# Placement of the early low-rank products in the TensorE step loop, and the form of the down-projection helper with its closing steps

A Trainium2 kernel in raw Bass, reviewed for correctness before it was run.

## The reference

~~~python
import numpy as np
import jax
import jax.numpy as jnp
def _softmax(x, axis=-1):
    return jax.nn.softmax(x, axis=axis)
def _gelu(x):
    return jax.nn.gelu(x, approximate=True)
def _silu(x):
    return jax.nn.silu(x)
def _sigmoid(x):
    return jax.nn.sigmoid(x)
def _layernorm(x, axis=-1, eps=1e-05):
    m = jnp.mean(x, axis=axis, keepdims=True)
    v = jnp.var(x, axis=axis, keepdims=True)
    return (x - m) / jnp.sqrt(v + eps)
def _scatter_add(tgt, idx, src, axis=0):
    return tgt.at[idx].add(src)
def _segment_sum(src, seg, n):
    return jax.ops.segment_sum(src, seg, n)
kernel_name = 'mk_adaln_ffn_d1_seqx_r4_67fd82'
def setup_inputs(seed: int=0):
    np.random.seed(seed)
    _w = jnp.asarray
    def _rec_inputs():
        import jax
        import jax.numpy as jnp
        _rk = jax.random.key(seed)
        x = -0.0003929 + 0.9999 * jax.random.normal(jax.random.fold_in(_rk, 1), (2, 1024, 256), jnp.float32)
        _lenS = 1024 - jax.random.randint(jax.random.fold_in(_rk, 7), (2,), 0, max(1, 1024 // 4) + 1, jnp.int32)
        _lenS2 = 1024 - jax.random.randint(jax.random.fold_in(_rk, 8), (2,), 0, max(1, 1024 // 4) + 1, jnp.int32)
        itok_B_0_7 = jax.random.randint(jax.random.fold_in(_rk, 11), (2,), 0, 8, jnp.int32)
        return (x, itok_B_0_7)
    x, itok_B_0_7 = _rec_inputs()
    def _L0_cond_setup():
        import jax, jax.numpy as jnp
        import numpy as np
        B, S, D, F = (32, 128, 256, 1024)
        R_COMMON, R_DOMAIN, E = (16, 16, 8)
        ALPHA = 2.0
        def _expert_lora(x, expert_ids, Wa, Wb):
            Ab = Wa[expert_ids]
            Bb = Wb[expert_ids]
            low = jnp.einsum('bsd,brd->bsr', x, Ab)
            return ALPHA * jnp.einsum('bsr,bor->bso', low, Bb)
        key = jax.random.key(seed)
        ks = jax.random.split(key, 12)
        sd = lambda k, shape: jax.random.normal(k, shape, dtype=jnp.float32) * (1.0 / np.sqrt(shape[-1]))
        return {'hidden_states': jax.random.normal(ks[0], (B, S, D), dtype=jnp.float32), 'expert_ids': jax.random.randint(ks[1], (B,), 0, E, dtype=jnp.int32), 'wi': sd(ks[2], (F, D)), 'wo': sd(ks[3], (D, F)), 'common_wi_a': sd(ks[4], (R_COMMON, D)), 'common_wi_b': sd(ks[5], (F, R_COMMON)), 'common_wo_a': sd(ks[6], (R_COMMON, F)), 'common_wo_b': sd(ks[7], (D, R_COMMON)), 'experts_wi_a': sd(ks[8], (E, R_DOMAIN, D)), 'experts_wi_b': sd(ks[9], (F, R_DOMAIN)) * jnp.ones((E, 1, 1)) * 0.0 + sd(ks[9], (E, F, R_DOMAIN)), 'experts_wo_a': sd(ks[10], (E, R_DOMAIN, F)), 'experts_wo_b': sd(ks[11], (E, D, R_DOMAIN))}
    _L0_cond_all = _L0_cond_setup()
    _L0_cond_in = {k: v for k, v in _L0_cond_all.items() if k in ('wi', 'wo', 'common_wi_a', 'common_wi_b', 'common_wo_a', 'common_wo_b', 'experts_wi_a', 'experts_wi_b', 'experts_wo_a', 'experts_wo_b')}
    del _L0_cond_all
    def _L0_ffn_setup():
        import jax, jax.numpy as jnp
        import numpy as np
        B, T, H = (8, 512, 256)
        F = 1024
        E = 8
        TOP_K = 2
        key = jax.random.key(seed)
        ks = jax.random.split(key, 6)
        s_h = 1.0 / np.sqrt(H)
        s_f = 1.0 / np.sqrt(F)
        return {'hidden_states': jax.random.normal(ks[0], (B, T, H), dtype=jnp.float32), 'gate_w': jax.random.uniform(ks[1], (H, E), minval=-s_h, maxval=s_h, dtype=jnp.float32), 'w1': jax.random.uniform(ks[2], (E, H, F), minval=-s_h, maxval=s_h, dtype=jnp.float32), 'b1': jax.random.uniform(ks[3], (E, F), minval=-s_h, maxval=s_h, dtype=jnp.float32), 'w2': jax.random.uniform(ks[4], (E, F, H), minval=-s_f, maxval=s_f, dtype=jnp.float32), 'b2': jax.random.uniform(ks[5], (E, H), minval=-s_f, maxval=s_f, dtype=jnp.float32)}
    _L0_ffn_all = _L0_ffn_setup()
    _L0_ffn_in = {k: v for k, v in _L0_ffn_all.items() if k in ('gate_w', 'w1', 'b1', 'w2', 'b2')}
    del _L0_ffn_all
    return {'x': x, 'itok_B_0_7': itok_B_0_7, 'L0_cond_wi': _L0_cond_in['wi'], 'L0_cond_wo': _L0_cond_in['wo'], 'L0_cond_common_wi_a': _L0_cond_in['common_wi_a'], 'L0_cond_common_wi_b': _L0_cond_in['common_wi_b'], 'L0_cond_common_wo_a': _L0_cond_in['common_wo_a'], 'L0_cond_common_wo_b': _L0_cond_in['common_wo_b'], 'L0_cond_experts_wi_a': _L0_cond_in['experts_wi_a'], 'L0_cond_experts_wi_b': _L0_cond_in['experts_wi_b'], 'L0_cond_experts_wo_a': _L0_cond_in['experts_wo_a'], 'L0_cond_experts_wo_b': _L0_cond_in['experts_wo_b'], 'L0_ffn_gate_w': _L0_ffn_in['gate_w'], 'L0_ffn_w1': _L0_ffn_in['w1'], 'L0_ffn_b1': _L0_ffn_in['b1'], 'L0_ffn_w2': _L0_ffn_in['w2'], 'L0_ffn_b2': _L0_ffn_in['b2']}
def reference(x, itok_B_0_7, L0_cond_wi, L0_cond_wo, L0_cond_common_wi_a, L0_cond_common_wi_b, L0_cond_common_wo_a, L0_cond_common_wo_b, L0_cond_experts_wi_a, L0_cond_experts_wi_b, L0_cond_experts_wo_a, L0_cond_experts_wo_b, L0_ffn_gate_w, L0_ffn_w1, L0_ffn_b1, L0_ffn_w2, L0_ffn_b2):
    import jax
    import jax.numpy as jnp
    def _L0_cond_ref(hidden_states, expert_ids, wi, wo, common_wi_a, common_wi_b, common_wo_a, common_wo_b, experts_wi_a, experts_wi_b, experts_wo_a, experts_wo_b):
        import jax, jax.numpy as jnp
        import numpy as np
        B, S, D, F = (32, 128, 256, 1024)
        R_COMMON, R_DOMAIN, E = (16, 16, 8)
        ALPHA = 2.0
        def _expert_lora(x, expert_ids, Wa, Wb):
            Ab = Wa[expert_ids]
            Bb = Wb[expert_ids]
            low = jnp.einsum('bsd,brd->bsr', x, Ab)
            return ALPHA * jnp.einsum('bsr,bor->bso', low, Bb)
        x = hidden_states
        hidden_i = jnp.einsum('bsd,fd->bsf', x, wi)
        hidden_i += ALPHA * jnp.einsum('bsr,fr->bsf', jnp.einsum('bsd,rd->bsr', x, common_wi_a), common_wi_b)
        hidden_i += _expert_lora(x, expert_ids, experts_wi_a, experts_wi_b)
        hidden_i = jax.nn.relu(hidden_i)
        hidden_o = jnp.einsum('bsf,df->bsd', hidden_i, wo)
        hidden_o += ALPHA * jnp.einsum('bsr,dr->bsd', jnp.einsum('bsf,rf->bsr', hidden_i, common_wo_a), common_wo_b)
        hidden_o += _expert_lora(hidden_i, expert_ids, experts_wo_a, experts_wo_b)
        return hidden_o
    def _L0_ffn_ref(hidden_states, gate_w, w1, b1, w2, b2):
        import jax, jax.numpy as jnp
        import numpy as np
        B, T, H = (8, 512, 256)
        F = 1024
        E = 8
        TOP_K = 2
        b, t, h = hidden_states.shape
        seq_rep = hidden_states.mean(axis=1)
        router_logits = seq_rep @ gate_w
        probs = jax.nn.softmax(router_logits.astype(jnp.float32), axis=-1)
        top_w, top_i = jax.lax.top_k(probs, TOP_K)
        top_w = top_w / top_w.sum(axis=-1, keepdims=True)
        top_w = top_w.astype(hidden_states.dtype)
        combine = jnp.zeros((b, E), dtype=hidden_states.dtype)
        combine = combine.at[jnp.arange(b)[:, None], top_i].set(top_w)
        out = jnp.zeros_like(hidden_states)
        for e in range(E):
            hmid = jax.nn.gelu(jnp.einsum('bth,hf->btf', hidden_states, w1[e]) + b1[e], approximate=False)
            y = jnp.einsum('btf,fh->bth', hmid, w2[e]) + b2[e]
            out = out + combine[:, e][:, None, None] * y
        return out
    x = x + _L0_ffn_ref(_L0_cond_ref(x, itok_B_0_7, L0_cond_wi, L0_cond_wo, L0_cond_common_wi_a, L0_cond_common_wi_b, L0_cond_common_wo_a, L0_cond_common_wo_b, L0_cond_experts_wi_a, L0_cond_experts_wi_b, L0_cond_experts_wo_a, L0_cond_experts_wo_b), L0_ffn_gate_w, L0_ffn_w1, L0_ffn_b1, L0_ffn_w2, L0_ffn_b2)
    return x
_drawn_inputs = setup_inputs
def setup_inputs(seed=0):
    import zlib
    import numpy as np
    out = dict(_drawn_inputs(seed))
    spreads = {}
    factors = {'L0_ffn_b1': 7.306, 'L0_ffn_b2': 6.188}
    for name, (base, spread) in spreads.items():
        noise = np.random.default_rng([zlib.crc32(name.encode()), seed]).standard_normal(out[name].shape)
        drawn = base * np.exp(spread * noise) if base else spread * noise
        out[name] = jnp.asarray(drawn.astype(out[name].dtype))
    for name, factor in factors.items():
        out[name] = (out[name] * factor).astype(out[name].dtype)
    return out
~~~

## The kernel before

This version passed the check below.

~~~python
from contextlib import ExitStack
import concourse.bass as bass
from concourse import mybir
F32 = mybir.dt.float32
F32R = mybir.dt.float32r
BF16 = mybir.dt.bfloat16
I32 = mybir.dt.int32
ALU = mybir.AluOpType
ACT = mybir.ActivationFunctionType
AX_X = mybir.AxisListType.X
P = 128
TOK = 512
LAG = 2
NH = LAG + 1
ALPHA = 2.0
TOP_K = 2
def build(nc, ids, xT, wiT, woT, lora, gate, w1, w2, b12, outT):
    D, NTOK = xT.shape
    F = wiT.shape[1]
    E = w1.shape[0]
    NB = ids.shape[1]
    KD = D // P
    FB = F // P
    CH = NTOK // NB // TOK
    NCH = NB * CH
    WCOL = 2 * KD * F
    DOWN = KD * F
    QCOL = WCOL // 4
    NQ = 4
    LR = lora.shape[1]
    G = LR // 3
    LCOL = lora.shape[2]
    assert QCOL == F and KD == 2 and FB == 8 and NB == 2 and CH == 2 and D == 2 * P
    N_COND = NCH * FB
    N_STEP = N_COND + NCH * TOP_K * FB
    def step_info(s):
        if s < N_COND:
            g, f = divmod(s, FB)
            return g, g, g // CH, 0, f, f == 0, f == FB - 1
        g, i = divmod(s - N_COND, TOP_K * FB)
        k, f = divmod(i, FB)
        return NCH + g, g, g // CH, k, f, i == 0, i == TOP_K * FB - 1
    def last_step(g):
        return FB * (g + 1) - 1 if g < NCH else N_COND + TOP_K * FB * (g - NCH + 1) - 1
    EXPERT_REGION = {(0, 0): 2, (0, 1): 0, (1, 0): 1, (1, 1): 2}
    REGION_FREE = {(0, 0): 0, (0, 1): last_step(CH - 1) + 1, (1, 0): N_COND,
                   (1, 1): last_step(NCH + CH - 1) - FB + 1}
    def region(s):
        _, _, b, k, _, _, _ = step_info(s)
        return b if s < N_COND else EXPERT_REGION[b, k]
    def up_piece(b, kd, f0, width):
        return b, kd * F + f0, width
    def down_piece(b, i):
        return b, DOWN + i * TOK, TOK
    Q, H = F // 4, F // 2
    PIECES = [up_piece(0, 0, 0, Q), up_piece(0, 1, 0, Q), up_piece(0, 0, Q, Q), up_piece(0, 1, Q, Q),
              down_piece(0, 0), up_piece(0, 0, H, H), up_piece(0, 1, H, H),
              down_piece(0, 1), down_piece(0, 2), down_piece(0, 3)]
    ROW0 = len(PIECES)
    PIECES += [up_piece(1, 0, 0, H), up_piece(1, 1, 0, H), up_piece(1, 0, H, H), up_piece(1, 1, H, H)]
    PIECES += [down_piece(1, i) for i in range(4)]
    SPARE = 2 * KD
    PIECE_BANK = [0, 1, 2, 3, SPARE, 2, 3, SPARE, 2, 3] + [SPARE] * (len(PIECES) - ROW0)
    def pieces_until(b, col, width):
        return max(n for n, (pb, at, w) in enumerate(PIECES) if pb == b and at < col + width and col < at + w) + 1
    def piece_before(n):
        return max((m for m in range(n) if PIECE_BANK[m] == PIECE_BANK[n]), default=None)
    UP_A, UP_B, DOWN_B, DOWN_A = 0, D, D + F, 2 * D + F
    LOTS = [[("A", UP_A, D), ("B", UP_B, Q)], [("B", UP_B + Q, H - Q)],
            [("B", DOWN_B, D), ("A", DOWN_A, Q)], [("B", UP_B + H, F - H)], [("A", DOWN_A + Q, F - Q)]]
    VECTOR_LOTS = (0, 1)
    def lot_cols(i):
        return slice(LOTS[i][0][1], LOTS[i][-1][1] + LOTS[i][-1][2])
    def lots_of(n):
        _, at, w = PIECES[n]
        if at < DOWN:
            a, b = (UP_A, D), (UP_B + at % F, w)
        else:
            a, b = (DOWN_A + (at - DOWN) // D * P, w // D * P), (DOWN_B, D)
        return [i for i, lot in enumerate(LOTS)
                if any(x < at + w and at < x + y for _, at, w in lot for x, y in (a, b))]
    X_AT = {2: 1, 12: 2, 18: 3}
    LORA_AT = {3: 0, 4: 1, 5: 2, 6: 3, 7: 4}
    PIECES_AT = {1: [5, 6], 2: [7], 3: [8], 4: [9]}
    PIECES_AT.update({s: [n] for s, n in zip((7, 8, 9, 10, 11, 13, 14, 15), range(ROW0, len(PIECES)))})
    EARLY_PRODUCTS = 4
    PRODUCTS_AT = {**PIECES_AT, 0: [4, 5, 6], 1: []}
    ROUTE_AT = {last_step(CH - 1) + 4: 0, last_step(NCH - 1) + 4: 1}
    QUARTER_AT = dict(zip((23, 25, 27, 29, 31, 33, 35, 37,
                           40, 42, 44, 46, 58, 60, 62, 64), range(NB * TOP_K * NQ)))
    DRAIN_AT = {last_step(g) + LAG: g for g in range(2 * NCH - 1)}
    NSUM = 3
    WARM_UP = 14
    with ExitStack() as ctx:
        def sb(name, shape, dt=F32):
            return ctx.enter_context(nc.sbuf_tensor(name, shape, dt))
        def sem(name):
            return ctx.enter_context(nc.semaphore(name))
        hid_ps = ctx.enter_context(nc.psum_tensor("hid_ps", [P, NH, TOK], F32))
        out_ps = ctx.enter_context(nc.psum_tensor("out_ps", [P, 2 * KD, TOK], F32))
        spare_ps = ctx.enter_context(nc.psum_tensor("spare_ps", [P, TOK], F32))
        x_sb = sb("x_sb", [P, KD, NTOK])
        act_hi = sb("act_hi", [P, NCH, KD, TOK], F32R)
        act_lo = sb("act_lo", [P, NCH, KD, TOK], F32R)
        w_hi = sb("w_hi", [P, 3, WCOL], F32R)
        w_lo = sb("w_lo", [P, 3, WCOL], F32R)
        stage = sb("stage", [P, NQ, QCOL])
        stage_cols = stage[:, :, :].rearrange("p q c -> p (q c)")
        w_sum = sb("w_sum", [P, NSUM, TOK])
        lora_raw = sb("lora_raw", [LR, LCOL])
        lora_st = sb("lora_st", [LR, LCOL], F32R)
        hid = sb("hid", [P, 2, TOK])
        zeros = hid[:, 0, 0:TOK // 2].bitcast(BF16)
        hid_hi = sb("hid_hi", [P, NH, TOK], F32R)
        hid_lo = sb("hid_lo", [P, NH, TOK], F32R)
        gate_sb = sb("gate_sb", [P, KD, E])
        bias_sb = sb("bias_sb", [P, NB, TOP_K, FB + KD])
        tok_sum = sb("tok_sum", [P, NCH, KD])
        rank = sb("rank", [P, E])
        logit = sb("logit", [P, E])
        neg_max = sb("neg_max", [P, 1])
        expo = sb("expo", [P, E])
        exp_sum = sb("exp_sum", [P, 1])
        prob = sb("prob", [P, E])
        key = sb("key", [P, E])
        onehot = sb("onehot", [P, E])
        small = sb("small", [P, 8])
        mix = sb("mix", [P, NB, TOP_K])
        mixed_b2 = sb("mixed_b2", [P, NB, 2, KD])
        chosen = sb("chosen", [P, NB, TOP_K], I32)
        s_gate, s_out = sem("s_gate"), sem("s_out")
        s_x0 = [sem(f"s_x0{kd}") for kd in range(KD)]
        s_x = [None] + [sem(f"s_x{c}") for c in range(1, NCH)]
        s_wi = {f0: sem(f"s_wi{f0}") for f0 in (0, Q, H)}
        s_wo = [sem(f"s_wo{h}") for h in range(2)]
        s_lora = [[sem(f"s_lora{b}{i}") for i in range(len(LOTS))] for b in range(NB)]
        s_stage = [sem(f"s_stage{q}") for q in range(NQ)]
        s_bias = [[sem(f"s_bias{b}{k}") for k in range(TOP_K)] for b in range(NB)]
        s_up = sem("s_up")
        s_down = sem("s_down")
        s_last = sem("s_last")
        s_prod = sem("s_prod")
        s_logit = sem("s_logit")
        s_hid = sem("s_hid")
        s_x0hi = sem("s_x0hi")
        s_xhi = sem("s_xhi")
        s_lhi = sem("s_lhi")
        s_whi = sem("s_whi")
        s_qhi = sem("s_qhi")
        s_chi = sem("s_chi")
        s_exp = sem("s_exp")
        s_hhi = sem("s_hhi")
        s_split = sem("s_split")
        s_wsum = sem("s_wsum")
        s_wlo = sem("s_wlo")
        s_qlo = sem("s_qlo")
        s_clo = sem("s_clo")
        s_route = sem("s_route")
        s_nmax = sem("s_nmax")
        s_pick = sem("s_pick")
        s_mix = sem("s_mix")
        s_b2 = sem("s_b2")
        s_fin = sem("s_fin")
        s_lastfin = sem("s_lastfin")
        s_x0lo = sem("s_x0lo")
        s_xlo = sem("s_xlo")
        s_llo = [[sem(f"s_llo{b}{i}") for i in range(len(LOTS))] for b in range(NB)]
        s_zero = sem("s_zero")
        s_rank = sem("s_rank")
        def f32(ap):
            return ap.bitcast(F32)
        def chunk(c):
            return slice(c * TOK, (c + 1) * TOK)
        def piece_cols(n):
            return slice(PIECES[n][1], PIECES[n][1] + PIECES[n][2])
        def piece_bank(n):
            bank = spare_ps[:, :] if PIECE_BANK[n] == SPARE else out_ps[:, PIECE_BANK[n], :]
            return bank[:, 0:PIECES[n][2]]
        def lora_lo(eng, b, i):
            for side, at, width in LOTS[i]:
                rows = slice(G, 2 * G) if side == "A" else slice(2 * G, 3 * G)
                part = lora_st[rows, at:at + width]
                yield eng, s_llo[b][i], part, lora_raw[rows, at:at + width]
        def load_x0(eng, kd):
            eng.dma_start(x_sb[:, kd, chunk(0)], xT[kd * P:(kd + 1) * P, chunk(0)]).then_inc(s_x0[kd], 16)
        def last_half(n):
            return n // 2, slice(n % 2 * TOK // 2, (n % 2 + 1) * TOK // 2)
        def store_half(eng, n):
            kd, half = last_half(n)
            cols = slice((NCH - 1) * TOK + half.start, (NCH - 1) * TOK + half.stop)
            eng.wait_ge(s_lastfin, n + 1)
            eng.dma_start(outT[kd * P:(kd + 1) * P, cols], x_sb[:, kd, cols]).then_inc(s_out, 16)
        block = ctx.enter_context(nc.Block())
        @block.sync
        def _(eng):
            def number(ap):
                return eng.value_load(ap, min_val=0, max_val=E - 1)
            def load_up(f0, f1):
                eng.dma_start(stage[:, 0:KD, f0:f1], wiT[:, f0:f1].rearrange("(k p) f -> p k f", p=P))\
                   .then_inc(s_wi[f0], 16)
            def load_down(h):
                eng.dma_start(stage[:, 2 + h, :].rearrange("p (f d) -> p f d", d=D),
                              woT[h * F // 2:(h + 1) * F // 2, :].rearrange("(f p) d -> p f d", p=P))\
                   .then_inc(s_wo[h], 16)
            def load_lora(b, i, e):
                cols = lot_cols(i)
                eng.dma_start(lora_raw[:, cols], lora[bass.ds(e, 1), :, cols].rearrange("e r c -> (e r) c"))\
                   .then_inc(s_lora[b][i], 16)
            load_up(0, Q)
            e = number(ids[0:1, 0:1])
            load_lora(0, 0, e)
            load_x0(eng, 1)
            load_lora(0, 1, e)
            load_up(Q, H)
            load_lora(0, 2, e)
            load_down(0)
            load_lora(0, 3, e)
            load_up(H, F)
            load_lora(0, 4, e)
            load_down(1)
            for c in range(1, NCH):
                eng.dma_start(x_sb[:, :, chunk(c)], xT[:, chunk(c)].rearrange("(k p) t -> p k t", p=P))\
                   .then_inc(s_x[c], 16)
            eng.dma_start(gate_sb[:, :, :], gate.rearrange("(k p) e -> p k e", p=P)).then_inc(s_gate, 16)
            e = number(ids[0:1, 1:2])
            for i in range(len(LOTS)):
                eng.wait_ge(s_llo[0][i], len(LOTS[i]))
                load_lora(1, i, e)
            quarter = 0
            for b in range(NB):
                for k in range(TOP_K):
                    eng.wait_ge(s_pick, TOP_K * b + k + 1)
                    e_bk = number(chosen[0:1, b, k:k + 1])
                    eng.dma_start(bias_sb[:, b, k, :], b12[bass.ds(e_bk, 1), :, :].rearrange("e p c -> (e p) c"))\
                       .then_inc(s_bias[b][k], 16)
                    for q in range(NQ):
                        if quarter < NQ:
                            eng.wait_ge(s_wsum, len(PIECES))
                        else:
                            eng.wait_ge(s_qlo, quarter - NQ + 1)
                        if q < 2:
                            src = w1[bass.ds(e_bk, 1), q * P:(q + 1) * P, :].rearrange("e p f -> (e p) f")
                            dst = stage[:, q, :]
                        else:
                            rows = slice((q - 2) * F // 2, (q - 1) * F // 2)
                            src = w2[bass.ds(e_bk, 1), rows, :].rearrange("e (f p) d -> p (e f) d", p=P)
                            dst = stage[:, q, :].rearrange("p (f d) -> p f d", d=D)
                        eng.dma_start(dst, src).then_inc(s_stage[q], 16)
                        quarter += 1
            for c in range(NCH - 1):
                for kd in range(KD):
                    eng.wait_ge(s_fin, KD * c + kd + 1)
                    eng.dma_start(outT[kd * P:(kd + 1) * P, chunk(c)], x_sb[:, kd, chunk(c)]).then_inc(s_out, 16)
            for n in range(0, 2 * KD, 2):
                store_half(eng, n)
            eng.wait_ge(s_out, 16 * ((NCH - 1) * KD + 2 * KD))
        @block.gpsimd
        def _(eng):
            last = []
            def after_last(s, count):
                if last:
                    eng.wait_ge(*last[0])
                last[:] = [(s, count)]
            for e in range(E):
                after_last(s_rank, e + 1)
                eng.memset(rank[:, e:e + 1], float(E - e)).then_inc(s_rank, 1)
            def x_lo(c):
                after_last(s_xlo, c)
                eng.wait_ge(s_xhi, c)
                eng.tensor_tensor(act_lo[:, c, :, :], x_sb[:, :, chunk(c)], f32(act_hi[:, c, :, :]),
                                  ALU.subtract).then_inc(s_xlo, 1)
            def factors_lo(b, i):
                eng.wait_ge(s_lhi, len(LOTS) * b + i + 1)
                for n, (_, s, part, raw) in enumerate(lora_lo(eng, b, i)):
                    after_last(s, n + 1)
                    eng.tensor_tensor(part, raw, f32(part), ALU.subtract).then_inc(s, 1)
            for i in range(len(LOTS)):
                if i not in VECTOR_LOTS:
                    factors_lo(0, i)
            for s in range(N_COND):
                if s in LORA_AT:
                    factors_lo(1, LORA_AT[s])
                if s in X_AT:
                    x_lo(X_AT[s])
        @block.scalar
        def _(eng):
            def x0_hi(kd):
                eng.wait_ge(s_x0[kd], 16)
                eng.activation(act_hi[:, 0, kd, :], x_sb[:, kd, chunk(0)], ACT.Copy).then_inc(s_x0hi, 1)
            def x_hi(c):
                eng.wait_ge(s_x[c], 16)
                eng.activation(act_hi[:, c, :, :], x_sb[:, :, chunk(c)], ACT.Copy).then_inc(s_xhi, 1)
            def lora_hi(b, i):
                eng.wait_ge(s_lora[b][i], 16)
                if b:
                    eng.wait_ge(s_prod, max(n for n in range(ROW0) if i in lots_of(n)) + 1)
                eng.activation(lora_st[:, lot_cols(i)], lora_raw[:, lot_cols(i)], ACT.Copy).then_inc(s_lhi, 1)
            def piece_hi(n):
                eng.wait_ge(s_wsum, n + 1)
                b, _, width = PIECES[n]
                eng.activation(w_hi[:, b, piece_cols(n)], w_sum[:, n % NSUM, 0:width], ACT.Copy).then_inc(s_whi, 1)
            def hidden(s):
                g, c, b, k, f, _, _ = step_info(s)
                eng.wait_ge(s_up, s + 1)
                if s < N_COND:
                    if s >= NH:
                        eng.wait_ge(s_down, s - NH + 1)
                    eng.activation(hid_hi[:, s % NH, :], hid_ps[:, s % NH, :], ACT.Relu).then_inc(s_hid, 1)
                else:
                    eng.wait_ge(s_split, s - 1)
                    if f == 0:
                        eng.wait_ge(s_bias[b][k], 16)
                    eng.activation(hid[:, s % 2, :], hid_ps[:, s % NH, :], ACT.Gelu,
                                   bias=bias_sb[:, b, k, f:f + 1]).then_inc(s_hid, 1)
            def cond_out(g):
                eng.wait_ge(s_down, last_step(g) + 1)
                for kd in range(KD):
                    eng.activation(act_hi[:, g, kd, :], out_ps[:, KD * (g % 2) + kd, :], ACT.Copy,
                                   accum_out=tok_sum[:, g, kd:kd + 1]).then_inc(s_chi, 1)
            def router_exp(b):
                eng.wait_ge(s_nmax, b + 1)
                eng.activation(expo[:, :], logit[:, :], ACT.Exp, bias=neg_max[:, 0:1],
                               accum_out=exp_sum[:, 0:1]).then_inc(s_exp, 1)
            def quarter_hi(n):
                e, q = divmod(n, NQ)
                b, k = divmod(e, TOP_K)
                eng.wait_ge(s_stage[q], 16 * (e + 1))
                if q == 0:
                    eng.wait_ge(s_down, REGION_FREE[b, k])
                scale = 1.0
                if q >= 2:
                    eng.wait_ge(s_mix, TOP_K * b + k + 1)
                    scale = mix[:, b, k:k + 1]
                eng.activation(w_hi[:, EXPERT_REGION[b, k], q * QCOL:(q + 1) * QCOL], stage[:, q, :], ACT.Copy,
                               scale=scale).then_inc(s_qhi, 1)
            load_x0(eng, 0)
            x0_hi(0)
            lora_hi(0, 0)
            x0_hi(1)
            lora_hi(0, 1)
            lora_hi(0, 2)
            for n in range(3):
                piece_hi(n)
            lora_hi(0, 3)
            piece_hi(3)
            for s in range(N_STEP):
                hidden(s)
                if s == 0:
                    piece_hi(4)
                    lora_hi(0, 4)
                for n in PIECES_AT.get(s, ()):
                    piece_hi(n)
                if s in X_AT:
                    x_hi(X_AT[s])
                if s in LORA_AT:
                    lora_hi(1, LORA_AT[s])
                if s in DRAIN_AT and DRAIN_AT[s] < NCH:
                    cond_out(DRAIN_AT[s])
                if s in ROUTE_AT:
                    router_exp(ROUTE_AT[s])
                if s in QUARTER_AT:
                    quarter_hi(QUARTER_AT[s])
            for n in range(1, 2 * KD, 2):
                store_half(eng, n)
        @block.tensor
        def _(eng):
            def three(out, w, a, start, stop, w_lo_ready=None):
                (w_h, w_l), (a_h, a_l) = w, a
                eng.matmul(out, w_h, a_h, start=start, stop=False)
                eng.matmul(out, w_h, a_l, start=False, stop=False)
                if w_lo_ready:
                    eng.wait_ge(*w_lo_ready)
                return eng.matmul(out, w_l, a_h, start=False, stop=stop)
            def lora_product(n):
                b, at, width = PIECES[n]
                out = piece_bank(n)
                for i in lots_of(n):
                    eng.wait_ge(s_llo[b][i], len(LOTS[i]))
                if piece_before(n) is not None:
                    eng.wait_ge(s_wsum, piece_before(n) + 1)
                if at < DOWN:
                    kd, f0 = divmod(at, F)
                    ins = eng.matmul(out, lora_st[:, UP_A + kd * P:UP_A + (kd + 1) * P],
                                     lora_st[:, UP_B + f0:UP_B + f0 + width], start=True, stop=True)
                else:
                    for j in range(width // D):
                        f = (at - DOWN) // D + j
                        ins = eng.matmul(out[:, j * D:(j + 1) * D], lora_st[:, DOWN_A + f * P:DOWN_A + (f + 1) * P],
                                         lora_st[:, DOWN_B:DOWN_B + D], start=True, stop=True)
                ins.then_inc(s_prod, 1)
            def up(s):
                g, c, b, k, f, first, _ = step_info(s)
                if s >= NH:
                    eng.wait_ge(s_split if s - NH < N_COND else s_hid, s - NH + 1)
                if s < N_COND:
                    if f == 0 and c:
                        eng.wait_ge(s_xlo, c)
                    if c % CH == 0 and s:
                        eng.wait_ge(s_wlo, pieces_until(b, F + f * P, P))
                else:
                    if first:
                        eng.wait_ge(s_clo, KD * (c + 1))
                    if f == 0 and c % CH == 0:
                        eng.wait_ge(s_qlo, NQ * (TOP_K * b + k) + 2)
                r = region(s)
                for kd in range(KD):
                    if s == 0:
                        eng.wait_ge(s_x0lo, kd + 1)
                        eng.wait_ge(s_whi, kd + 1)
                    cols = slice(kd * F + f * P, kd * F + (f + 1) * P)
                    ins = three(hid_ps[:, s % NH, :], (w_hi[:, r, cols], w_lo[:, r, cols]),
                                (act_hi[:, c, kd, :], act_lo[:, c, kd, :]), kd == 0, kd == KD - 1,
                                (s_wlo, kd + 1) if s == 0 else None)
                ins.then_inc(s_up, 1)
            def down(s, blocks=range(KD)):
                g, c, b, k, f, first, last = step_info(s)
                eng.wait_ge(s_split, s + 1)
                if s < N_COND:
                    if c % CH == 0:
                        eng.wait_ge(s_wlo, pieces_until(b, DOWN + f * D, D))
                elif f % (FB // 2) == 0 and c % CH == 0:
                    eng.wait_ge(s_qlo, NQ * (TOP_K * b + k) + 3 + f // (FB // 2))
                r = region(s)
                for kd in blocks:
                    bank = KD * (g % 2) + kd
                    if first:
                        if g < 2:
                            eng.wait_ge(s_wsum, max(n for n in range(ROW0) if PIECE_BANK[n] == bank) + 1)
                        elif g - 2 < NCH:
                            eng.wait_ge(s_clo, KD * (g - 2) + kd + 1)
                        else:
                            eng.wait_ge(s_fin, KD * (g - 2 - NCH) + kd + 1)
                    cols = slice(DOWN + f * D + kd * P, DOWN + f * D + (kd + 1) * P)
                    ins = three(out_ps[:, bank, :], (w_hi[:, r, cols], w_lo[:, r, cols]),
                                (hid_hi[:, s % NH, :], hid_lo[:, s % NH, :]), first, last)
                if last and g == 2 * NCH - 1:
                    ins.then_inc(s_last, 1)
                elif kd == KD - 1:
                    ins.then_inc(s_down, 1)
            def router_logits(b):
                if b == 0:
                    eng.wait_ge(s_gate, 16)
                eng.wait_ge(s_wsum, len(PIECES))
                eng.wait_ge(s_chi, KD * CH * (b + 1))
                if b:
                    eng.wait_ge(s_nmax, b)
                n = 0
                for c in range(CH * b, CH * (b + 1)):
                    for kd in range(KD):
                        ins = eng.matmul(spare_ps[:, 0:E], tok_sum[:, c, kd:kd + 1].to_broadcast([P, P]),
                                         gate_sb[:, kd, :], start=(n == 0), stop=(n == CH * KD - 1))
                        n += 1
                ins.then_inc(s_logit, 1)
            def warm_up(count):
                for _ in range(count):
                    eng.matmul(hid_ps[:, 0, :], zeros[:, 0:P], zeros, start=True, stop=True)
            eng.wait_ge(s_zero, 1)
            warm_up(WARM_UP)
            for n in range(EARLY_PRODUCTS):
                lora_product(n)
            for s in range(N_STEP):
                up(s)
                if s >= LAG:
                    down(s - LAG)
                for n in PRODUCTS_AT.get(s, ()):
                    lora_product(n)
                if s in ROUTE_AT:
                    router_logits(ROUTE_AT[s])
            for kd in range(KD):
                for s in range(N_STEP - LAG, N_STEP):
                    down(s, [kd])
        @block.vector
        def _(eng):
            def factors_lo(b, i):
                eng.wait_ge(s_lhi, len(LOTS) * b + i + 1)
                for _, s, part, raw in lora_lo(eng, b, i):
                    eng.tensor_tensor(part, raw, f32(part), ALU.subtract).then_inc(s, 1)
            def x0_lo(kd):
                eng.wait_ge(s_x0hi, kd + 1)
                eng.tensor_tensor(act_lo[:, 0, kd, :], x_sb[:, kd, chunk(0)], f32(act_hi[:, 0, kd, :]),
                                  ALU.subtract).then_inc(s_x0lo, 1)
            def piece_sum(n):
                b, at, width = PIECES[n]
                if b == 0:
                    if at < DOWN:
                        eng.wait_ge(s_wi[at % F], 16)
                    else:
                        eng.wait_ge(s_wo[(at - DOWN) // QCOL], 16)
                eng.wait_ge(s_prod, n + 1)
                if n >= NSUM:
                    eng.wait_ge(s_wlo, n - NSUM + 1)
                eng.scalar_tensor_tensor(out=w_sum[:, n % NSUM, 0:width], in0=piece_bank(n), scalar=ALPHA,
                                         in1=stage_cols[:, piece_cols(n)], op0=ALU.mult, op1=ALU.add)\
                   .then_inc(s_wsum, 1)
            def piece_lo(n):
                b, _, width = PIECES[n]
                cols = piece_cols(n)
                eng.wait_ge(s_whi, n + 1)
                eng.tensor_tensor(w_lo[:, b, cols], w_sum[:, n % NSUM, 0:width], f32(w_hi[:, b, cols]),
                                  ALU.subtract).then_inc(s_wlo, 1)
            def make_pieces(lot):
                for n in lot:
                    piece_sum(n)
                for n in lot:
                    piece_lo(n)
            def split(s):
                eng.wait_ge(s_hid, s + 1)
                lo, hi = hid_lo[:, s % NH, :], hid_hi[:, s % NH, :]
                if s >= NH:
                    eng.wait_ge(s_down, s - NH + 1)
                if s < N_COND:
                    ins = eng.scalar_tensor_tensor(out=lo, in0=hid_ps[:, s % NH, :], scalar=0.0, in1=f32(hi),
                                                   op0=ALU.max, op1=ALU.subtract)
                else:
                    eng.tensor_copy(hi, hid[:, s % 2, :]).then_inc(s_hhi, 1)
                    eng.wait_ge(s_hhi, s - N_COND + 1)
                    ins = eng.tensor_tensor(lo, hid[:, s % 2, :], f32(hi), ALU.subtract)
                ins.then_inc(s_split, 1)
            def cond_lo(g):
                for kd in range(KD):
                    eng.wait_ge(s_chi, KD * g + kd + 1)
                    eng.tensor_tensor(act_lo[:, g, kd, :], out_ps[:, KD * (g % 2) + kd, :],
                                      f32(act_hi[:, g, kd, :]), ALU.subtract).then_inc(s_clo, 1)
            def result(g):
                c = g - NCH
                b = c // CH
                eng.wait_ge(s_down, last_step(g) + 1)
                for kd in range(KD):
                    eng.wait_ge(s_b2, 2 * (b + 1))
                    eng.scalar_tensor_tensor(out=x_sb[:, kd, chunk(c)], in0=out_ps[:, KD * (g % 2) + kd, :],
                                             scalar=mixed_b2[:, b, 1, kd:kd + 1], in1=x_sb[:, kd, chunk(c)],
                                             op0=ALU.add, op1=ALU.add).then_inc(s_fin, 1)
            def quarter_lo(n):
                e, q = divmod(n, NQ)
                b, k = divmod(e, TOP_K)
                cols = slice(q * QCOL, (q + 1) * QCOL)
                r = EXPERT_REGION[b, k]
                eng.wait_ge(s_qhi, n + 1)
                if q < 2:
                    ins = eng.tensor_tensor(w_lo[:, r, cols], stage[:, q, :], f32(w_hi[:, r, cols]), ALU.subtract)
                else:
                    ins = eng.scalar_tensor_tensor(out=w_lo[:, r, cols], in0=stage[:, q, :],
                                                   scalar=mix[:, b, k:k + 1], in1=f32(w_hi[:, r, cols]),
                                                   op0=ALU.mult, op1=ALU.subtract)
                ins.then_inc(s_qlo, 1)
            links = [0]
            def link(ins):
                links[0] += 1
                ins.then_inc(s_route, 1)
                eng.wait_ge(s_route, links[0])
            max1, key1, max2, key2, inv, pair, inv_pair = (small[:, i:i + 1] for i in range(7))
            def router_start(b):
                eng.wait_ge(s_logit, b + 1)
                if b:
                    eng.wait_ge(s_exp, b)
                link(eng.tensor_scalar(logit[:, :], spare_ps[:, 0:E], 1.0 / (CH * TOK), None, ALU.mult))
                link(eng.tensor_reduce(max1, logit[:, :], AX_X, ALU.max))
                eng.tensor_scalar(neg_max[:, :], max1, -1.0, None, ALU.mult).then_inc(s_nmax, 1)
            def router_softmax(b):
                eng.wait_ge(s_exp, b + 1)
                link(eng.reciprocal(inv, exp_sum[:, :]))
                link(eng.tensor_scalar(prob[:, :], expo[:, :], inv, None, ALU.mult))
            def pick(b, k, top, top_key):
                link(eng.tensor_reduce(top, prob[:, :], AX_X, ALU.max))
                link(eng.scalar_tensor_tensor(out=key[:, :], in0=prob[:, :], scalar=top, in1=rank[:, :],
                                              op0=ALU.is_equal, op1=ALU.mult))
                link(eng.tensor_reduce(top_key, key[:, :], AX_X, ALU.max))
                eng.tensor_scalar(chosen[:, b, k:k + 1], top_key, -1.0, float(E), ALU.mult, ALU.add)\
                   .then_inc(s_pick, 1)
            def router_pick_first(b):
                if b == 0:
                    eng.wait_ge(s_rank, E)
                pick(b, 0, max1, key1)
                link(eng.tensor_scalar(onehot[:, :], rank[:, :], key1, None, ALU.is_equal))
                link(eng.scalar_tensor_tensor(out=prob[:, :], in0=onehot[:, :], scalar=-2.0, in1=prob[:, :],
                                              op0=ALU.mult, op1=ALU.add))
            def router_pick_second(b):
                pick(b, 1, max2, key2)
            def router_mix(b):
                link(eng.tensor_tensor(pair, max1, max2, ALU.add))
                link(eng.reciprocal(inv_pair, pair))
                eng.tensor_tensor(mix[:, b, 0:1], max1, inv_pair, ALU.mult).then_inc(s_mix, 1)
                eng.tensor_tensor(mix[:, b, 1:2], max2, inv_pair, ALU.mult).then_inc(s_mix, 1)
            def mix_b2(b):
                eng.wait_ge(s_mix, TOP_K * (b + 1))
                for k in range(TOP_K):
                    eng.wait_ge(s_bias[b][k], 16)
                eng.tensor_scalar(mixed_b2[:, b, 0, :], bias_sb[:, b, 0, FB:FB + KD], mix[:, b, 0:1], None,
                                  ALU.mult).then_inc(s_b2, 1)
                eng.wait_ge(s_b2, 2 * b + 1)
                eng.scalar_tensor_tensor(out=mixed_b2[:, b, 1, :], in0=bias_sb[:, b, 1, FB:FB + KD],
                                         scalar=mix[:, b, 1:2], in1=mixed_b2[:, b, 0, :],
                                         op0=ALU.mult, op1=ALU.add).then_inc(s_b2, 1)
            eng.memset(zeros, 0.0).then_inc(s_zero, 1)
            x0_lo(0)
            factors_lo(0, 0)
            x0_lo(1)
            factors_lo(0, 1)
            for n in range(NSUM):
                piece_sum(n)
            piece_lo(0)
            piece_lo(1)
            piece_sum(3)
            piece_lo(2)
            piece_lo(3)
            make_pieces((4,))
            route_parts = (router_softmax, router_pick_first, router_pick_second, router_mix, mix_b2)
            for s in range(N_STEP):
                if s in ROUTE_AT:
                    router_start(ROUTE_AT[s])
                split(s)
                make_pieces(PIECES_AT.get(s, ()))
                if s in DRAIN_AT:
                    g = DRAIN_AT[s]
                    cond_lo(g) if g < NCH else result(g)
                for at, b in ROUTE_AT.items():
                    if s - at in (0, 1):
                        for part in (route_parts[:2], route_parts[2:4])[s - at]:
                            part(b)
                    if s - at == 5:
                        mix_b2(b)
                if s in QUARTER_AT:
                    quarter_lo(QUARTER_AT[s])
            for n in range(2 * KD):
                kd, half = last_half(n)
                cols = slice((NCH - 1) * TOK + half.start, (NCH - 1) * TOK + half.stop)
                eng.wait_ge(s_last, kd + 1)
                eng.scalar_tensor_tensor(out=x_sb[:, kd, cols], in0=out_ps[:, KD * ((2 * NCH - 1) % 2) + kd, half],
                                         scalar=mixed_b2[:, NB - 1, 1, kd:kd + 1], in1=x_sb[:, kd, cols],
                                         op0=ALU.add, op1=ALU.add).then_inc(s_lastfin, 1)
def kernel(**inputs):
    import numpy as np
    import concourse.bacc as bacc
    from concourse.bass_utils import run_bass_kernel_spmd
    a = {name: np.asarray(v) for name, v in inputs.items()}
    x = a["x"]
    NB, S, D = x.shape
    E, _, F = a["L0_ffn_w1"].shape
    def t(v):
        return np.swapaxes(v, -1, -2)
    def factors(common, own):
        rows = np.concatenate([np.broadcast_to(common, (E,) + common.shape), own], axis=1)
        return np.concatenate([rows] * 3, axis=1)
    lora = np.concatenate([
        factors(a["L0_cond_common_wi_a"], a["L0_cond_experts_wi_a"]),
        factors(t(a["L0_cond_common_wi_b"]), t(a["L0_cond_experts_wi_b"])),
        factors(t(a["L0_cond_common_wo_b"]), t(a["L0_cond_experts_wo_b"])),
        factors(a["L0_cond_common_wo_a"], a["L0_cond_experts_wo_a"]),
    ], axis=2)
    arrays = {
        "ids": a["itok_B_0_7"].reshape(1, NB),
        "xT": t(x.reshape(NB * S, D)),
        "wiT": t(a["L0_cond_wi"]),
        "woT": t(a["L0_cond_wo"]),
        "lora": lora,
        "gate": a["L0_ffn_gate_w"],
        "w1": a["L0_ffn_w1"],
        "w2": a["L0_ffn_w2"],
        "b12": np.concatenate([t(a["L0_ffn_b1"].reshape(E, F // P, P)), t(a["L0_ffn_b2"].reshape(E, D // P, P))],
                              axis=2),
    }
    nc = bacc.Bacc("TRN2", target_bir_lowering=False, num_devices=1)
    given, args = {}, []
    for name, v in arrays.items():
        v = np.ascontiguousarray(v)
        given[f"in_{name}"] = v
        args.append(nc.dram_tensor(f"in_{name}", v.shape, mybir.dt.from_np(v.dtype), kind="ExternalInput").ap())
    outT = nc.dram_tensor("outT", (D, NB * S), F32, kind="ExternalOutput").ap()
    build(nc, *args, outT)
    r = run_bass_kernel_spmd(nc, [given], core_ids=[0])
    return t(r.results[0]["outT"]).reshape(NB, S, D)
~~~

## The change

The kernel runs a LoRA-conditioned FFN and a top-2 expert FFN as one stream of 96 up/down steps, with each fp32 operand split into high and low float32r parts. The change moves low-rank products 5 and 6 from step 0 to step 1, so that `up(1)` is issued sooner and each product sits in the step where its piece is consumed. It also simplifies `down`: the helper always covers both output blocks, and the last two steps call it the same way as every other step.

~~~diff
--- before.py
+++ after.py
@@ -83,9 +83,9 @@
     LORA_AT = {3: 0, 4: 1, 5: 2, 6: 3, 7: 4}
     PIECES_AT = {1: [5, 6], 2: [7], 3: [8], 4: [9]}
     PIECES_AT.update({s: [n] for s, n in zip((7, 8, 9, 10, 11, 13, 14, 15), range(ROW0, len(PIECES)))})
     EARLY_PRODUCTS = 4
-    PRODUCTS_AT = {**PIECES_AT, 0: [4, 5, 6], 1: []}
+    PRODUCTS_AT = {**PIECES_AT, 0: [4], 1: [5, 6]}
     ROUTE_AT = {last_step(CH - 1) + 4: 0, last_step(NCH - 1) + 4: 1}
     QUARTER_AT = dict(zip((23, 25, 27, 29, 31, 33, 35, 37,
                            40, 42, 44, 46, 58, 60, 62, 64), range(NB * TOP_K * NQ)))
     DRAIN_AT = {last_step(g) + LAG: g for g in range(2 * NCH - 1)}
@@ -411,18 +411,18 @@
                     ins = three(hid_ps[:, s % NH, :], (w_hi[:, r, cols], w_lo[:, r, cols]),
                                 (act_hi[:, c, kd, :], act_lo[:, c, kd, :]), kd == 0, kd == KD - 1,
                                 (s_wlo, kd + 1) if s == 0 else None)
                 ins.then_inc(s_up, 1)
-            def down(s, blocks=range(KD)):
+            def down(s):
                 g, c, b, k, f, first, last = step_info(s)
                 eng.wait_ge(s_split, s + 1)
                 if s < N_COND:
                     if c % CH == 0:
                         eng.wait_ge(s_wlo, pieces_until(b, DOWN + f * D, D))
                 elif f % (FB // 2) == 0 and c % CH == 0:
                     eng.wait_ge(s_qlo, NQ * (TOP_K * b + k) + 3 + f // (FB // 2))
                 r = region(s)
-                for kd in blocks:
+                for kd in range(KD):
                     bank = KD * (g % 2) + kd
                     if first:
                         if g < 2:
                             eng.wait_ge(s_wsum, max(n for n in range(ROW0) if PIECE_BANK[n] == bank) + 1)
@@ -465,11 +465,10 @@
                 for n in PRODUCTS_AT.get(s, ()):
                     lora_product(n)
                 if s in ROUTE_AT:
                     router_logits(ROUTE_AT[s])
-            for kd in range(KD):
-                for s in range(N_STEP - LAG, N_STEP):
-                    down(s, [kd])
+            for s in range(N_STEP - LAG, N_STEP):
+                down(s)
         @block.vector
         def _(eng):
             def factors_lo(b, i):
                 eng.wait_ge(s_lhi, len(LOTS) * b + i + 1)
~~~

## The check

The check is the build for the chip, then a run in the instruction-level simulator with its race detector on. The run must end, and the outputs must be finite and agree with the reference within bounds. The ways it can end:

A. it passes
B. a data race: two accesses to the same memory (SBUF, PSUM or DRAM) that nothing orders, a PSUM bank conflict among them
C. a semaphore race: a wait that different increments can meet, or an increment or clear that is not ordered with a wait and can change what the wait sees
D. deadlock or hang: instructions wait on each other for ever, whether the build finds the cycle, the simulator stops, or the run times out
E. NaN or inf turns up in an output or on the way
F. wrong values: finite, but they differ from the reference by more than the check allows
G. a read of memory that was never written or still holds another tile's data, or an access out of bounds
H. the build refuses the kernel: no space, an operand or instruction that the hardware rules do not allow, or a check of the builder such as low-precision accumulation
I. the chip stops the program with an error

## The review, before the run

**Product schedule, `0: [4], 1: [5, 6]`.**
- TensorE now issues up(0), product 4, up(1), products 5 and 6, up(2), down(0).
- `up(1)` needs `s_wlo >= 2` (pieces 0 and 1), and VectorE makes pieces 0 to 4 before its step loop. Piece 4 needs `s_prod >= 5`, and product 4 is still issued right after up(0). There is no cycle.
- VectorE calls `make_pieces([5, 6])` after split(1), which needs hidden(1) and so up(2nd). Products 5 and 6 follow that up directly.
- Product 5 reuses bank 2 and product 6 reuses bank 3. `eng.wait_ge(s_wsum, piece_before(n) + 1)` waits for 3 and 4, so the earlier piece has been read.
- Their factors come from lots 0 and 3. `s_llo[0][0]` comes from VectorE and `s_llo[0][3]` from GpSimd, and neither depends on up(1).
- Product order is still 0, 1, 2, …, so `s_prod` counts keep their meaning. `lora_hi(1, 0)` at step 3 waits for `s_prod >= 7`, which step 1 supplies.
- Product 7 at step 2 uses the spare bank and waits for `s_wsum >= 5`. This is safe.

**Other buffers in the loop.** The waits for `w_sum`, `hid_ps`, `hid_hi`/`hid_lo`, `act_lo` and the stage quarters are unchanged. The first-write guards on the `out_ps` banks are unchanged too. The matmuls and their start/stop flags are the same. In the tail only the interleaving of banks 2 and 3 differs, and these are separate accumulation groups in separate banks. Numerics and shapes do not change.

**`s_down` counts.** The old tail called `down(94, [0])` with no increment and `down(94, [1])` with one. The new `down(94)` gives one increment. Steps 0 to 94 give 95, as before.

**`s_last` counts: the place that deserves the least trust.** N_STEP = 32 + 4·2·8 = 96, so the last step is s = 95 with g = 7 = `2 * NCH - 1` and `last` true.
- The increment is written after the block loop, at the indentation of the `for`, not inside it: `if last and g == 2 * NCH - 1: ins.then_inc(s_last, 1)`. It fires once per call of `down`.
- Before the change, the tail called `down(95, [0])` and `down(95, [1])`. That gave two increments, one per output block.
- After it, `down(95)` is called once and `ins` is only the kd = 1 matmul. `s_last` ends at 1. No other instruction increments it.

The consumer was not changed. VectorE's final loop runs n = 0..3 with `kd, half = last_half(n)` and `eng.wait_ge(s_last, kd + 1)`.
- For n = 0 and 1, kd = 0: the wait for 1 is met once all the matmuls of step 95 are done.
- For n = 2, kd = 1: the wait is for `s_last >= 2`, and the value stays at 1 for ever.

VectorE therefore stops with `s_lastfin` at 2. SyncE's `store_half(eng, 2)` waits for `s_lastfin >= 3`, and ScalarE's `store_half(eng, 3)` waits for 4. SyncE cannot reach its last `s_out` wait. TensorE and GpSimd have finished, so nothing can release the others.

**Could something fail earlier?** The one increment of `s_last` follows both blocks, so the kd = 0 reads of bank 2 are ordered after its writes. Every reordered product keeps its semaphore waits. No operand changes its form, so the build has nothing new to refuse. The last half of the last chunk is never stored, but the run never reaches an output comparison.

Chances: A 2%, B 2%, C 1%, D 93%, E 0.5%, F 0.5%, G 0.5%, H 0.3%, I 0.2%.

Forecast: D.

## The result

The version deadlocked.

~~~text
DeadlockException: Deadlock detected!
simulate(): machine quiescent with 7 timeline(s) still parked — deadlock:
  core 0 I-280: parked on SemWait { wait: SyncWait { sync_type: semaphore, id: 155, ant_name: Some("s_lastfin"), wait_mode: sem_ge_imm, wait_value: Some(3), wait_reg: None }, receive_overhead_ns: 0 }
  core 0 I-2958: parked on SemWait { wait: SyncWait { sync_type: semaphore, id: 132, ant_name: Some("s_last"), wait_mode: sem_ge_imm, wait_value: Some(2), wait_reg: None }, receive_overhead_ns: 7 }
  core 0 I-2960: parked on DeviceAcquire { device: Engine { engine: DVE, component: WAIT_STAGE }, role: OTHER, parts: DeviceParts { mask: 65535, mode: 0 } }
  core 0 I-2965: parked on DeviceAcquire { device: Engine { engine: DVE, component: WAIT_STAGE }, role: OTHER, parts: DeviceParts { mask: 65535, mode: 0 } }
  core 0 I-2969: parked on SemWait { wait: SyncWait { sync_type: semaphore, id: 97, ant_name: Some("barrier_Pool_Activation_PE_DVE_SP_release"), wait_mode: sem_ge_imm, wait_value: Some(1), wait_reg: None }, receive_overhead_ns: 12 }
  core 0 I-2975: parked on SemWait { wait: SyncWait { sync_type: semaphore, id: 96, ant_name: Some("barrier_Pool_Activation_PE_DVE_SP_gather"), wait_mode: sem_ge_imm, wait_value: Some(4), wait_reg: None }, receive_overhead_ns: 8 }
  core 0 I-768: parked on SemWait { wait: SyncWait { sync_type: semaphore, id: 155, ant_name: Some("s_lastfin"), wait_mode: sem_ge_imm, wait_value: Some(4), wait_reg: None }, receive_overhead_ns: 4 }
  Core 0: DVE is stuck at I-2958 (TensorScalarPtr, kernel.py:627): s_last (Sem132) is 1 and must be >= 2. Everything found on this core that adds to it has run; PE I-2283 (Matmult, kernel.py:373) is the last in program order.
  Core 0: ACT is stuck at I-768 (DMACopy, kernel.py:192): s_lastfin (Sem155) is 2 and must be >= 4. DVE I-2958 (TensorScalarPtr, kernel.py:627) would add 1, but DVE is stuck at it; 1 more instruction would add to it.
  Core 0: PL is stuck at I-2975 (EventSemaphore, just after kernel.py:270): barrier_Pool_Activation_PE_DVE_SP_gather (Sem96) is 1 and must be >= 4. SP I-2972 (Drain, just after kernel.py:192) would add 1, but comes 2 instructions after I-280, where SP is stuck; 2 more instructions would add to it.
  Core 0: PE is stuck at I-2969 (EventSemaphore, just after kernel.py:373): barrier_Pool_Activation_PE_DVE_SP_release (Sem97) is 0 and must be >= 1. PL I-2976 (EventSemaphore) would add 4, but comes 1 instruction after I-2975, where PL is stuck.
[cut]
~~~

## The repair

A later version passed the same check. Against the failing version:

~~~diff
--- before.py
+++ after.py
@@ -433,9 +433,9 @@
                     cols = slice(DOWN + f * D + kd * P, DOWN + f * D + (kd + 1) * P)
                     ins = three(out_ps[:, bank, :], (w_hi[:, r, cols], w_lo[:, r, cols]),
                                 (hid_hi[:, s % NH, :], hid_lo[:, s % NH, :]), first, last)
-                if last and g == 2 * NCH - 1:
-                    ins.then_inc(s_last, 1)
-                elif kd == KD - 1:
+                    if s == N_STEP - 1:
+                        ins.then_inc(s_last, 1)
+                if s < N_STEP - 1:
                     ins.then_inc(s_down, 1)
             def router_logits(b):
                 if b == 0:
~~~

## Why

**The fault.** The failing `down` places its increments after the loop `for kd in range(KD):`.

- `if last and g == 2 * NCH - 1:` followed by `ins.then_inc(s_last, 1)` fires once per call, on the kd = 1 matmul.
- In the version before, the tail was `for kd in range(KD):` around `down(s, [kd])`. The last step was therefore called twice, once per block, and `s_last` reached 2.
- The change calls `down(s)` once for each of the last two steps. N_STEP is 32 + 4·16 = 96, and only s = 95 has `last` true with g = 7. `s_last` therefore receives one increment in the whole program.

The count was held by the shape of the calls, not by the increment line. That line is not in the diff, yet its meaning changed.

**Order of events.** On TensorE the increment belongs to the last matmul of `down(95)`, at the end of its stream. On VectorE the waits `eng.wait_ge(s_last, kd + 1)` stand in the closing loop, after all 96 splits.

1. n = 0 and n = 1 have kd = 0 and wait for 1. TensorE's only increment meets both, and `s_lastfin` reaches 2.
2. n = 2 has kd = 1 and waits for 2. The message gives the same state: `s_last (Sem132) is 1 and must be >= 2. Everything found on this core that adds to it has run`.
3. SyncE has stored n = 0 and stands at `store_half` for n = 2, which needs `s_lastfin` at 3.
4. ScalarE has stored n = 1 and stands at n = 3, which needs 4. Both depend on VectorE.
5. TensorE and GpSimd have finished their work and are parked at the closing barrier, which the stuck engines never reach.

This is not a cycle. One wait has no increment left to meet it, and the other parked instructions are its consequences.

**The repair.** These lines cure the fault:

- `if s == N_STEP - 1:` with `ins.then_inc(s_last, 1)`, moved inside the block loop, fires after the last matmul of kd = 0 and again after that of kd = 1. `s_last` reaches 2.
- This is more than a matching count. The value 1 again means that block 0 is complete, which is what n = 0 and n = 1 wait for. VectorE may then read bank 2 while TensorE works on bank 3.

The line `if s < N_STEP - 1:` replaces the `elif`. It leaves `s_down` at one increment for each of steps 0 to 94, because the old `elif kd == KD - 1` was always true once the loop covered both blocks. The test `s == N_STEP - 1` selects the same step as `last and g == 2 * NCH - 1`. Only the indentation of the increment matters here.

The repair leaves the new `PRODUCTS_AT` and the new tail loop as they were, and that version passed. Neither the product schedule nor the interleaving of the closing matmuls was a fault in itself.

**Not settled.** Putting the `blocks` parameter and the two-call tail back while keeping the new `PRODUCTS_AT` should also work, but it was not run. Nothing shown gives timings for either tail.

## On a chip

The same program should hang on a chip: only one instruction raises `s_last`, so the wait for 2 can never be met, and rows 128 to 255 of the last 512 columns of `outT` would never be stored. This rests on the code and on the Trainium skill's "Debugging Trainium Hangs", which names an unsatisfiable semaphore wait as a cause of kernel hangs. It was not run on a chip.

## The review in hindsight

The review was right in both the letter and the mechanism. The deciding step was to count calls, not lines: "It fires once per call of `down`", followed by two calls for step 95 before the change and one after it. It then carried that count to the unchanged consumer, `eng.wait_ge(s_last, kd + 1)`, and found n = 2 to be the first wait that cannot be met. The tool's values agree: `s_last` at 1 against 2, and `s_lastfin` at 2 with SyncE waiting for 3 and ScalarE for 4.

It also closed the more conspicuous half of the diff, the moved products 5 and 6, with bank reuse and `s_prod` counts. The passing repair keeps that half.

One small flaw is the wording "so up(2nd)" in the product section, which should read `up(1)`. Nothing depends on it.

## What to carry to other kernels

When a change alters how often a helper is called, or merges several calls into one with a loop inside, recount every semaphore increment the helper makes, including those on lines the diff does not touch. Compare the new total with the largest value any engine waits for. An increment placed after a loop counts calls, while one inside it counts iterations, so for a consumer that waits for `kd + 1`, check that the count reaches the number of blocks and that no value is raised before its block's last matmul.
